# Band-score phase folded into the attention block: window products and the chunked token scatter on GpSimd, piecewise reductions between the VectorE row maxima

A Trainium2 kernel in raw Bass, reviewed for correctness before it was run.

## The reference

~~~python
import numpy as np
import jax
import jax.numpy as jnp
def _softmax(x, axis=-1):
    return jax.nn.softmax(x, axis=axis)
def _gelu(x):
    return jax.nn.gelu(x, approximate=True)
def _silu(x):
    return jax.nn.silu(x)
def _sigmoid(x):
    return jax.nn.sigmoid(x)
def _layernorm(x, axis=-1, eps=1e-05):
    m = jnp.mean(x, axis=axis, keepdims=True)
    v = jnp.var(x, axis=axis, keepdims=True)
    return (x - m) / jnp.sqrt(v + eps)
def _scatter_add(tgt, idx, src, axis=0):
    return tgt.at[idx].add(src)
def _segment_sum(src, seg, n):
    return jax.ops.segment_sum(src, seg, n)
kernel_name = 'mk_prb_d1_jaxref_r4_a04eaa'
def setup_inputs(seed: int=0):
    np.random.seed(seed)
    _w = jnp.asarray
    def _L0_attn_setup():
        import jax, jax.numpy as jnp
        import numpy as np
        B, L, E, H, WINDOW = (4, 256, 256, 16, 4)
        D = E // H
        SCALING = D ** (-0.5)
        def _get_relative_embeddings(emb, length):
            pad_length = max(length - (WINDOW + 1), 0)
            if pad_length > 0:
                emb = jnp.pad(emb, ((0, 0), (pad_length, pad_length), (0, 0)))
            start = max(WINDOW + 1 - length, 0)
            return emb[:, start:start + 2 * length - 1]
        def _rel_to_abs(x):
            bh, length, _ = x.shape
            x = jnp.pad(x, ((0, 0), (0, 0), (0, 1)))
            xf = x.reshape(bh, length * 2 * length)
            xf = jnp.pad(xf, ((0, 0), (0, length - 1)))
            xfin = xf.reshape(bh, length + 1, 2 * length - 1)
            return xfin[:, :length, length - 1:]
        def _abs_to_rel(x):
            bh, length, _ = x.shape
            x = jnp.pad(x, ((0, 0), (0, 0), (0, length - 1)))
            xf = x.reshape(bh, length * (2 * length - 1))
            xf = jnp.pad(xf, ((0, 0), (length, 0)))
            xfin = xf.reshape(bh, length, 2 * length)
            return xfin[:, :, 1:]
        key = jax.random.key(seed)
        ks = jax.random.split(key, 12)
        s = E ** (-0.5)
        return {'hidden_states': jax.random.normal(ks[0], (B, L, E), dtype=jnp.float32), 'Wq': jax.random.normal(ks[1], (E, E), dtype=jnp.float32) * s, 'bq': jnp.zeros((E,), dtype=jnp.float32), 'Wk': jax.random.normal(ks[2], (E, E), dtype=jnp.float32) * s, 'bk': jnp.zeros((E,), dtype=jnp.float32), 'Wv': jax.random.normal(ks[3], (E, E), dtype=jnp.float32) * s, 'bv': jnp.zeros((E,), dtype=jnp.float32), 'Wo': jax.random.normal(ks[4], (E, E), dtype=jnp.float32) * s, 'bo': jnp.zeros((E,), dtype=jnp.float32), 'emb_rel_k': jax.random.normal(ks[5], (1, 2 * WINDOW + 1, D), dtype=jnp.float32) * SCALING, 'emb_rel_v': jax.random.normal(ks[6], (1, 2 * WINDOW + 1, D), dtype=jnp.float32) * SCALING}
    _L0_attn_in = _L0_attn_setup()
    def _L0_ffn_setup():
        import jax, jax.numpy as jnp
        import numpy as np
        HIDDEN = 256
        FFN = 1024
        NUM_EXPERTS = 8
        TOP_K = 2
        BATCH, SEQ = (2, 512)
        key = jax.random.key(seed)
        ks = jax.random.split(key, 6)
        s_h = 1.0 / np.sqrt(HIDDEN)
        s_f = 1.0 / np.sqrt(FFN)
        return {'hidden_states': jax.random.normal(ks[0], (BATCH, SEQ, HIDDEN), jnp.float32), 'gate_w': jax.random.uniform(ks[1], (HIDDEN, NUM_EXPERTS), jnp.float32, -s_h, s_h), 'gate_b': jax.random.uniform(ks[2], (NUM_EXPERTS,), jnp.float32, -s_h, s_h), 'w1': jax.random.uniform(ks[3], (NUM_EXPERTS, HIDDEN, FFN), jnp.float32, -s_h, s_h), 'w3': jax.random.uniform(ks[4], (NUM_EXPERTS, HIDDEN, FFN), jnp.float32, -s_h, s_h), 'w2': jax.random.uniform(ks[5], (NUM_EXPERTS, FFN, HIDDEN), jnp.float32, -s_f, s_f)}
    _L0_ffn_in = _L0_ffn_setup()
    _d = {'L0_attn_hidden_states': _L0_attn_in['hidden_states'], 'L0_attn_Wq': _L0_attn_in['Wq'], 'L0_attn_bq': _L0_attn_in['bq'], 'L0_attn_Wk': _L0_attn_in['Wk'], 'L0_attn_bk': _L0_attn_in['bk'], 'L0_attn_Wv': _L0_attn_in['Wv'], 'L0_attn_bv': _L0_attn_in['bv'], 'L0_attn_Wo': _L0_attn_in['Wo'], 'L0_attn_bo': _L0_attn_in['bo'], 'L0_attn_emb_rel_k': _L0_attn_in['emb_rel_k'], 'L0_attn_emb_rel_v': _L0_attn_in['emb_rel_v'], 'L0_ffn_gate_w': _L0_ffn_in['gate_w'], 'L0_ffn_gate_b': _L0_ffn_in['gate_b'], 'L0_ffn_w1': _L0_ffn_in['w1'], 'L0_ffn_w3': _L0_ffn_in['w3'], 'L0_ffn_w2': _L0_ffn_in['w2']}
    _x0 = _d['L0_attn_hidden_states']
    _d['L0_attn_hidden_states'] = jax.random.normal(jax.random.fold_in(jax.random.key(seed), 1), (4, 1024, 256), dtype=_x0.dtype)
    del _x0
    return _d
def reference(L0_attn_hidden_states, L0_attn_Wq, L0_attn_bq, L0_attn_Wk, L0_attn_bk, L0_attn_Wv, L0_attn_bv, L0_attn_Wo, L0_attn_bo, L0_attn_emb_rel_k, L0_attn_emb_rel_v, L0_ffn_gate_w, L0_ffn_gate_b, L0_ffn_w1, L0_ffn_w3, L0_ffn_w2):
    def _L0_attn_ref(hidden_states, Wq, bq, Wk, bk, Wv, bv, Wo, bo, emb_rel_k, emb_rel_v):
        import jax, jax.numpy as jnp
        import numpy as np
        B, L, E, H, WINDOW = (4, 256, 256, 16, 4)
        D = E // H
        SCALING = D ** (-0.5)
        def _get_relative_embeddings(emb, length):
            pad_length = max(length - (WINDOW + 1), 0)
            if pad_length > 0:
                emb = jnp.pad(emb, ((0, 0), (pad_length, pad_length), (0, 0)))
            start = max(WINDOW + 1 - length, 0)
            return emb[:, start:start + 2 * length - 1]
        def _rel_to_abs(x):
            bh, length, _ = x.shape
            x = jnp.pad(x, ((0, 0), (0, 0), (0, 1)))
            xf = x.reshape(bh, length * 2 * length)
            xf = jnp.pad(xf, ((0, 0), (0, length - 1)))
            xfin = xf.reshape(bh, length + 1, 2 * length - 1)
            return xfin[:, :length, length - 1:]
        def _abs_to_rel(x):
            bh, length, _ = x.shape
            x = jnp.pad(x, ((0, 0), (0, 0), (0, length - 1)))
            xf = x.reshape(bh, length * (2 * length - 1))
            xf = jnp.pad(xf, ((0, 0), (length, 0)))
            xfin = xf.reshape(bh, length, 2 * length)
            return xfin[:, :, 1:]
        bsz, tgt_len, _ = hidden_states.shape
        def shape(t):
            return t.reshape(bsz, tgt_len, H, D).transpose(0, 2, 1, 3).reshape(bsz * H, tgt_len, D)
        q = shape((hidden_states @ Wq + bq) * SCALING)
        k = shape(hidden_states @ Wk + bk)
        v = shape(hidden_states @ Wv + bv)
        src_len = k.shape[1]
        attn_weights = jnp.einsum('btd,bsd->bts', q, k)
        rel_k = _get_relative_embeddings(emb_rel_k, src_len)
        rel_logits = jnp.einsum('btd,md->btm', q, rel_k[0])
        attn_weights = attn_weights + _rel_to_abs(rel_logits)
        attn_probs = jax.nn.softmax(attn_weights, axis=-1)
        attn_output = jnp.einsum('bts,bsd->btd', attn_probs, v)
        rel_v = _get_relative_embeddings(emb_rel_v, src_len)
        rel_weights = _abs_to_rel(attn_probs)
        attn_output = attn_output + jnp.einsum('btm,md->btd', rel_weights, rel_v[0])
        out = attn_output.reshape(bsz, H, tgt_len, D).transpose(0, 2, 1, 3).reshape(bsz, tgt_len, E)
        return out @ Wo + bo
    def _L0_ffn_ref(hidden_states, gate_w, gate_b, w1, w3, w2):
        import jax, jax.numpy as jnp
        import numpy as np
        HIDDEN = 256
        FFN = 1024
        NUM_EXPERTS = 8
        TOP_K = 2
        BATCH, SEQ = (2, 512)
        B, S, D = hidden_states.shape
        T = B * S
        x = hidden_states.reshape(T, D)
        logits = x @ gate_w + gate_b
        probs = jax.nn.softmax(logits.astype(jnp.float32), axis=-1)
        top_w, top_idx = jax.lax.top_k(probs, TOP_K)
        top_w = top_w / jnp.sum(top_w, axis=-1, keepdims=True)
        combine = jnp.zeros((T, NUM_EXPERTS), jnp.float32)
        combine = combine.at[jnp.arange(T)[:, None], top_idx].set(top_w)
        combine = combine.astype(x.dtype)
        h = jax.nn.silu(jnp.einsum('td,edf->tef', x, w1)) * jnp.einsum('td,edf->tef', x, w3)
        out_e = jnp.einsum('tef,efd->ted', h, w2)
        out = jnp.einsum('ted,te->td', out_e, combine)
        return out.reshape(B, S, D)
    x = L0_attn_hidden_states
    xn = _layernorm(x, axis=-1)
    x = x + _L0_attn_ref(xn, L0_attn_Wq, L0_attn_bq, L0_attn_Wk, L0_attn_bk, L0_attn_Wv, L0_attn_bv, L0_attn_Wo, L0_attn_bo, L0_attn_emb_rel_k, L0_attn_emb_rel_v) + _L0_ffn_ref(xn, L0_ffn_gate_w, L0_ffn_gate_b, L0_ffn_w1, L0_ffn_w3, L0_ffn_w2)
    return x
_drawn_inputs = setup_inputs
def setup_inputs(seed=0):
    import zlib
    import numpy as np
    out = dict(_drawn_inputs(seed))
    spreads = {'L0_attn_bq': (0.0, 0.8),
     'L0_attn_bk': (0.0, 0.8),
     'L0_attn_bv': (0.0, 0.1),
     'L0_attn_bo': (0.0, 0.1)}
    factors = {'L0_attn_emb_rel_k': 8.0, 'L0_attn_emb_rel_v': 8.0, 'L0_ffn_gate_b': 3.805}
    for name, (base, spread) in spreads.items():
        noise = np.random.default_rng([zlib.crc32(name.encode()), seed]).standard_normal(out[name].shape)
        drawn = base * np.exp(spread * noise) if base else spread * noise
        out[name] = jnp.asarray(drawn.astype(out[name].dtype))
    for name, factor in factors.items():
        out[name] = (out[name] * factor).astype(out[name].dtype)
    return out
~~~

## The kernel before

This version passed the check below.

Parts that the change does not touch are left out, as marked.

~~~python
import concourse.bass as bass
from concourse import mybir
from contextlib import ExitStack
F32 = mybir.dt.float32
BF16 = mybir.dt.bfloat16
ALU = mybir.AluOpType
ACT = mybir.ActivationFunctionType
AX = mybir.AxisListType
P = 128
NB, L, E = 4, 1024, 256
H, D = 16, 16
T = NB * L
NT = T // P
TB = L // P
KC = E // P
CH = 512
NC = T // CH
CT = CH // P
W = 4
NM = 2 * W + 1
HG = 4
NG = NB * H // HG
VW = 32
ROWS = 6 * D
MROWS = 2
BW = P + 2 * W
X = 8
F = 1024
FC = F // P
TS = 2 * P
NS = 2 * T // TS + X - 1
N_ZERO = NS * TS // P // 6
FAR = -1e30
EPS = 1e-5
Q_PARTS = (0, 0, 0, 1, 1, 2)
K_PARTS = (0, 1, 2, 0, 1, 0)
def after(eng, sem, value):
    if not (isinstance(value, int) and value <= 0):
        eng.wait_ge(sem, value)
def scratch(nc):
    def dram(name, shape, dt):
        return nc.dram_tensor(name, shape, dt, kind="Internal").ap()
# ... lines 43 to 53 left out
def norm_and_project(nc, c, dr, x, Wq, bq, Wk, bk, Wv, bv, rel_k, gate_w, gate_b, band, logits):
    with ExitStack() as ctx:
        def sb(name, shape, dt=F32):
            return ctx.enter_context(nc.sbuf_tensor("a_" + name, shape, dt))
        def ps(name, shape, dt=F32):
            return ctx.enter_context(nc.psum_tensor("a_" + name, shape, dt))
        def sem(name):
            return ctx.enter_context(nc.semaphore("a_" + name))
# ... lines 62 to 98 left out
        N_LOAD = 3 + 2 + 1 + 8 + 2
        RELW = NM * H
        RG = RELW + X
        with nc.Block() as block:
            @block.sync
            def _(sp):
                for n, src in (("q", Wq), ("k", Wk), ("v", Wv)):
                    sp.dma_start(w[n][:], src.rearrange("(k p) e -> p k e", p=P)).then_inc(w_in, 16)
                for i, src in enumerate((bq, bk)):
                    sp.dma_start(bcol[:, i, :], src.rearrange("(k p) -> p k", p=P),
                                 allow_slow_non_contiguous=True).then_inc(w_in, 16)
                sp.dma_start(bvb[:], bv.rearrange("(o e) -> o e", o=1).broadcast_to([P, E])).then_inc(w_in, 16)
                for h in range(8):
                    sp.dma_start(relk[h * D:(h + 1) * D, :], rel_k[0].rearrange("m d -> d m"),
                                 allow_slow_non_contiguous=True).then_inc(w_in, 16)
                sp.dma_start(gw[:], gate_w.rearrange("(k p) e -> p k e", p=P)).then_inc(w_in, 16)
                sp.dma_start(gb[:], gate_b.rearrange("(o e) -> o e", o=1).broadcast_to([P, X])).then_inc(w_in, 16)
                sp.wait_ge(const_ok, 1)
                for a in (dr["k"], dr["v"]):
                    for r in (0, W + T):
                        sp.dma_start(a[r:r + W, :], zpad[:]).then_inc(st_pad, 16)
                sp.dma_start(xt[:], x_v[0]).then_inc(x_in, 16)
                def chunk(b, u, more=True):
                    n = 2 * b + u
                    sp.wait_ge(xn_ok, n + 1)
                    if more:
                        sp.dma_start(xt[:], x_v[n + 1]).then_inc(x_in, 16)
                    sp.dma_start(rows_view(dr["xn"])[n], xn[:]).then_inc(st_xn, 16)
                    sp.wait_ge(v_out, n + 1)
                    sp.dma_start(rows_view(dr["v"], W)[n], vrow[:]).then_inc(st_v, 16)
                    sp.dma_start(rows_view(dr["vx"])[n], vx[:].rearrange("p i h v -> p i (h v)")).then_inc(st_v, 16)
                    sp.wait_ge(parts_ok, n + 1)
                    for j in range(6):
                        for a, (stack, parts) in enumerate(((dr["sq"], Q_PARTS), (dr["sk"], K_PARTS))):
                            for k in range(KC):
                                dst = stack[b, 2 * k:2 * k + 2, :, j * D:(j + 1) * D, u * CH:(u + 1) * CH].rearrange(
                                    "g h d c -> (g h) d c")
                                sp.dma_start(dst, part[parts[j]][:, a * KC + k, :]).then_inc(st_parts, 16)
                    sp.wait_ge(krow_ok, n + 1)
                    sp.dma_start(rows_view(dr["k"], W)[n], krow[:]).then_inc(st_rows, 16)
# ... lines 139 to 145 left out
                sp.wait_ge(st_pad, 64)
                sp.wait_ge(st_xn, 16 * NC)
                sp.wait_ge(st_v, 32 * NC)
                sp.wait_ge(st_parts, 16 * 24 * NC)
                sp.wait_ge(st_rows, 32 * NC)
            @block.gpsimd
            def _(pool):
# ... lines 153 to 165 left out
                nc.gpsimd.tensor_tensor(rk[:], relk[:].rearrange("p (m o) -> p m o", o=1).broadcast_to([P, NM, 8]),
                                        hmask[:].rearrange("p (o h) -> p o h", o=1).broadcast_to([P, NM, 8]),
                                        ALU.mult).then_inc(const_ok, 1)
            @block.vector
            def _(dve):
                dve.wait_ge(w_in, 16 * N_LOAD)
                dve.wait_ge(const_ok, 3)
                with dve.Fori(0, NC) as n:
                    STEPS = 4
# ... lines 175 to 262 left out
            def _(pe):
                pe.wait_ge(w_in, 16 * N_LOAD)
                pe.wait_ge(const_ok, 7)
                with pe.Fori(0, NC) as n:
# ... lines 267 to 288 left out
                    for a in range(2):
                        for i in range(CT):
                            for k in range(KC):
                                o = (i % 2) * E + k * P
                                last = nc.tensor.transpose(pqk[:, 2 * a + i // 2, o:o + P],
                                                           qkT[:, a * KC + k, i * P:(i + 1) * P], c["ident"][:])
                    last.then_inc(rows_ok, 1)
                    for i in range(CT):
                        for k in range(KC):
                            o = (i % 2) * RG + k * NM * 8
                            last = nc.tensor.matmul(pT[:, i // 2, o:o + NM * 8], qkT[:, k, i * P:(i + 1) * P],
                                                    rk[:].rearrange("p m h -> p (m h)"), start=True, stop=True)
                        o = (i % 2) * RG + RELW
                        for k in range(KC):
                            last = nc.tensor.matmul(pT[:, i // 2, o:o + X], xnT[:, k, i * P:(i + 1) * P], gw[:, k, :],
                                                    start=(k == 0), stop=(k == KC - 1))
                    last.then_inc(rel_ok, 1)
def band_scores(nc, c, dr, band, bmax):
    with ExitStack() as ctx:
        def sb(name, shape, dt=F32):
            return ctx.enter_context(nc.sbuf_tensor("b_" + name, shape, dt))
        def sem(name):
            return ctx.enter_context(nc.semaphore("b_" + name))
        BUF = 2
        q = sb("q", [P, BUF, E])
        ks = sb("ks", [P, BUF, NM * E])
        prod = sb("prod", [P, BUF, NM, H, D])
        dot = sb("dot", [P, BUF, NM * H])
        q_in = [sem(f"q_in{i}") for i in range(BUF)]
        mul_ok, sum_ok, chain = sem("mul_ok"), sem("sum_ok"), sem("chain")
        q_v = dr["q"].rearrange("(n p) e -> n p e", p=P)
        def windows(n):
            v = dr["k"][0:T, :].rearrange("(n p) e -> n p e", p=P)[n]
            return bass.AP(v.tensor, v.offset, [[E, P], [1, NM * E]])
        with nc.Block() as block:
            @block.sync
            def _(sp):
                def load(t, u):
                    sp.dma_start(q[:, u, :], q_v[t]).then_inc(q_in[u], 16)
                    sp.dma_start(ks[:, u, :], windows(t)).then_inc(q_in[u], 16)
                for u in range(BUF):
                    load(u, u)
                with sp.Fori(0, NT // BUF - 1) as r:
                    for u in range(BUF):
                        sp.wait_ge(mul_ok, BUF * r + u + 1)
                        load(BUF * r + BUF + u, u)
            @block.gpsimd
            def _(pool):
                with pool.Fori(0, NT // BUF) as r:
                    for u in range(BUF):
                        pool.wait_ge(q_in[u], 32 * r + 32)
                        pool.wait_ge(sum_ok, BUF * r)
                        nc.gpsimd.tensor_tensor(
                            prod[:, u].rearrange("p m h d -> p m (h d)"), ks[:, u, :].rearrange("p (m e) -> p m e", m=NM),
                            q[:, u:u + 1, :].broadcast_to([P, NM, E]), ALU.mult).then_inc(mul_ok, 1)
            @block.vector
            def _(dve):
                with dve.Fori(0, NT // BUF) as r:
                    for u in range(BUF):
                        t = r * BUF + u
                        dve.wait_ge(mul_ok, t + 1)
                        nc.vector.tensor_reduce(dot[:, u, :], prod[:, u].rearrange("p m h d -> p (m h) d"),
                                                AX.X, ALU.add).then_inc(sum_ok, 1)
                        dve.wait_ge(sum_ok, t + 1)
                        b = band[:, t, :, :].rearrange("p m h -> p (m h)")
                        nc.vector.tensor_tensor(b, b, dot[:, u, :], ALU.add).then_inc(chain, 1)
                        dve.wait_ge(chain, t + 1)
                        nc.vector.tensor_reduce(bmax[:, t, :], band[:, t, :, :].rearrange("p m h -> p h m"), AX.X, ALU.max)
def attention(nc, c, dr, bmax, neg, oa, dst, zero_out):
    XS = 2 * TB * HG
    QUOTA = 52
    B1, B2, BP = 3, 3, 3
    with ExitStack() as ctx:
        def sb(name, shape, dt=F32):
            return ctx.enter_context(nc.sbuf_tensor("t_" + name, shape, dt))
        def ps(name, shape, dt=F32):
            return ctx.enter_context(nc.psum_tensor("t_" + name, shape, dt))
        def sem(name):
            return ctx.enter_context(nc.semaphore("t_" + name))
        def sems(name):
            return [sem(f"{name}{i}") for i in range(2)]
        q1 = sb("q1", [P, 2, HG, L], BF16)
        k1 = sb("k1", [P, 2, HG, L], BF16)
        q2 = sb("q2", [P, 2, HG, L], BF16)
        k2 = sb("k2", [P, 2, HG, L], BF16)
        vx = sb("vx", [P, 2, TB, HG * VW])
        pr = sb("pr", [P, BP, HG, CH])
        mx = sb("mx", [P, HG, TB, 2])
        ma = sb("ma", [P, HG, TB])
        mb = sb("mb", [P, HG, TB])
        mparts = sb("mparts", [P, 4, HG, TB], BF16)
        mt = sb("mt", [2 * HG * TB, P], BF16)
        ot = sb("ot", [P, CH])
        xn = sb("xn", [P, NT, E])
        xn_in, sent = sem("xn_in"), sem("sent")
        s1 = ps("s1", [P, B1, CH])
        s2 = ps("s2", [P, B2, CH])
        po = ps("po", [P, CH])
        misc = ps("misc", [P, CH])
        in1, in2, vin, ones_ok = sems("in1_"), sems("in2_"), sems("vin"), sem("ones_ok")
        zeros_ok = sem("zeros_ok")
        s1_ok, mx_ok, chain, mparts_ok, mt_ps_ok, mt_ok, m_in = (
            sem("s1_ok"), sem("mx_ok"), sem("chain"), sem("mparts_ok"), sem("mt_ps_ok"), sem("mt_ok"), sem("m_in"))
        s2_ok, exp_ok, pv_ok, ot_ok, otT_ok, oa_ok = (
            sem("s2_ok"), sem("exp_ok"), sem("pv_ok"), sem("ot_ok"), sem("otT_ok"), sem("oa_ok"))
        sq = dr["sq"].rearrange("b g h r c -> (b g) r h c")
        sk = dr["sk"].rearrange("b g h r c -> (b g) r h c")
        vd = dr["vx"].rearrange("(b i p) (g v) -> b g p i v", p=P, i=TB, v=HG * VW)
        def turn(u, n, per_group):
            return (u * per_group + n) % 3
        def freed(g, u, n, per_group):
            return g * per_group + n - 2 + (1 if u == 0 and n < 2 else 0)
        def far_pieces(tile, half):
            a, b = max(tile * P - W, half * CH), min(tile * P + P + W, half * CH + CH)
            return [(a - half * CH, b - a, a - (tile * P - W))] if a < b else []
        with nc.Block() as block:
            @block.sync
            def _(sp):
                def load1(g, u):
                    for dst, src in ((q1, sq), (k1, sk)):
                        sp.dma_start(dst[0:ROWS, u], src[g]).then_inc(in1[u], 16)
                def load2(g, b, gg, u):
                    for dst, src in ((q2, sq), (k2, sk)):
                        sp.dma_start(dst[0:ROWS, u], src[g]).then_inc(in2[u], 16)
                    sp.dma_start(vx[:, u], vd[b, gg]).then_inc(vin[u], 16)
                def maximum(g, u):
                    sp.wait_ge(mt_ok, g + 1)
                    for j in range(MROWS):
                        sp.dma_start(q2[ROWS + j:ROWS + j + 1, u].rearrange("o h (i t) -> o (h i) t", t=P),
                                     mt[j * HG * TB:(j + 1) * HG * TB, :]).then_inc(m_in, 16)
                load1(0, 0)
                load1(1, 1)
                load2(0, 0, 0, 0)
                sp.dma_start(xn[:], dr["xn"].rearrange("(n p) e -> p n e", p=P)).then_inc(xn_in, 16)
                maximum(0, 0)
                load2(1, 0, 1, 1)
                def step(g, b2, g2, u, more1=True, more2=True):
                    if more1:
                        sp.wait_ge(s1_ok, XS * (g + 2))
                        load1(g + 3, 1 - u)
                    maximum(g + 1, 1 - u)
                    if more2:
                        sp.wait_ge(pv_ok, 2 * TB * (g + 1))
                        load2(g + 2, b2, g2, u)
                sp.wait_ge(s1_ok, XS)
                load1(2, 0)
                step(0, 0, 2, 0)
                step(1, 0, 3, 1)
                with sp.Fori(0, NB - 2) as r:
                    for v in range(4):
                        step(4 * r + 2 + v, r + 1, v, v % 2)
                step(10, 3, 0, 0)
                step(11, 3, 1, 1)
                step(12, 3, 2, 0)
                step(13, 3, 3, 1, more1=False)
                step(14, 0, 0, 0, more1=False, more2=False)
            @block.gpsimd
            def _(pool):
                for u in range(2):
                    nc.gpsimd.memset(k2[ROWS:ROWS + MROWS, u], 1.0).then_inc(ones_ok, 1)
                pool.wait_ge(zero_out, 16 * N_ZERO)
                pool.wait_ge(xn_in, 16)
                for t in range(NT):
                    for k in range(2):
                        nc.gpsimd.indirect_dma_start(
                            out=dr["xs"], out_offset=bass.IndirectOffsetOnAxis(ap=dst[:, t, k:k + 1], axis=0),
                            in_=xn[:, t, :], in_offset=None).then_inc(sent, 16)
                pool.wait_ge(sent, 32 * NT)
            @block.tensor
            def _(pe):
                def pass1(g, u, n):
                    h, i, half, bank = n // (2 * TB), n // 2 % TB, n % 2, turn(u, n, XS)
                    after(pe, mx_ok, freed(g, u, n, XS))
                    far = far_pieces(i, half)
                    last = nc.tensor.matmul(s1[:, bank, :], q1[0:ROWS, u, h, i * P:(i + 1) * P],
                                            k1[0:ROWS, u, h, half * CH:(half + 1) * CH], start=True, stop=not far)
                    for a, m, j in far:
                        last = nc.tensor.matmul(s1[:, bank, a:a + m], c["ident16"][:], c["far"][:, j:j + m],
                                                start=False, stop=True)
                    last.then_inc(s1_ok, 1)
                def pass2(g, u, n):
                    half, i, h, bank = n // (TB * HG), n // HG % TB, n % HG, turn(u, n, XS)
                    after(pe, exp_ok, freed(g, u, n, XS))
                    far = far_pieces(i, half)
                    last = nc.tensor.matmul(s2[:, bank, :], k2[0:ROWS + MROWS, u, h, i * P:(i + 1) * P],
                                            q2[0:ROWS + MROWS, u, h, half * CH:(half + 1) * CH],
                                            start=True, stop=not far)
# ... lines 476 to 496 left out
                def maximum_rows(g, outs):
                    pe.wait_ge(mparts_ok, g + 1)
                    after(pe, oa_ok, outs)
                    nc.tensor.transpose(misc[:, 0:P // 2].bitcast(BF16), mparts[:].rearrange("p j h i -> p (j h i)"),
                                        c["ident16"][:]).then_inc(mt_ps_ok, 1)
                def group(g, u, k, more=True, carried=True):
                    pe.wait_ge(in2[u], 32 * k)
                    pe.wait_ge(vin[u], 16 * k)
# ... lines 505 to 528 left out
                maximum_rows(0, 0)
                group(0, 0, 1, carried=False)
                with pe.Fori(0, NG // 2 - 1) as r:
                    group(2 * r + 1, 1, r + 1)
                    group(2 * r + 2, 0, r + 2)
                group(NG - 1, 1, NG // 2, more=False)
                values(NG - 1, 1, 2 * TB - 1)
                output_rows(NG - 1, 1, NG)
            @block.vector
            def _(dve):
                CHAIN = 4
                bmax_v = bmax[:].rearrange("p (b i) (g h) -> p b g h i", i=TB, h=HG)
                neg_v = neg[:].rearrange("p (b i) (g h) -> p b g h i", i=TB, h=HG)
                def maxima(b, v):
                    def link(ins, k):
                        ins.then_inc(chain, 1)
                        dve.wait_ge(chain, g * CHAIN + k)
                    g, u = NG // NB * b + v, v % 2
                    for n in range(XS):
                        dve.wait_ge(s1_ok, g * XS + n + 1)
                        nc.vector.reduce_max(mx[:, n // (2 * TB), n // 2 % TB, n % 2:n % 2 + 1],
                                             s1[:, turn(u, n, XS), :], AX.X).then_inc(mx_ok, 1)
                    dve.wait_ge(mx_ok, (g + 1) * XS)
                    link(nc.vector.tensor_tensor(ma[:], mx[:, :, :, 0], mx[:, :, :, 1], ALU.max), 1)
                    link(nc.vector.tensor_tensor(mb[:], ma[:], bmax_v[:, b, v], ALU.max), 2)
                    link(nc.vector.tensor_scalar(mparts[:, 0], mb[:], -1.0, None, ALU.mult), 3)
                    link(nc.vector.scalar_tensor_tensor(out=mparts[:, 1], in0=mb[:], scalar=-1.0, in1=mparts[:, 0],
                                                        op0=ALU.mult, op1=ALU.subtract), 4)
                    nc.vector.tensor_tensor(neg_v[:, b, v], mparts[:, 0], mparts[:, 1], ALU.add).then_inc(mparts_ok, 1)
                    dve.wait_ge(mt_ps_ok, g + 1)
                    after(dve, m_in, 16 * MROWS * g)
                    nc.vector.tensor_copy(mt[:], misc[0:2 * HG * TB, 0:P // 2].bitcast(BF16)).then_inc(mt_ok, 1)
                nc.vector.memset(mparts[:], 0.0).then_inc(zeros_ok, 1)
                dve.wait_ge(zeros_ok, 1)
                for v in range(NG // NB):
                    maxima(0, v)
                with dve.Fori(1, NB) as b:
                    for v in range(NG // NB):
                        maxima(b, v)
            @block.scalar
            def _(act):
                def copy_sums(g, half):
                    act.wait_ge(pv_ok, 2 * TB * g + TB * (half + 1))
                    after(act, otT_ok, 2 * g + half)
                    nc.scalar.copy(ot[:], po[:]).then_inc(ot_ok, 1)
                oa_v = oa[:].rearrange("p (b s i) (g h) v -> p b s g i h v", i=CT, s=2, h=HG)
                def keep_rows(b, v, half):
                    act.wait_ge(otT_ok, 2 * (NG // NB * b + v) + half + 1)
                    nc.scalar.copy(oa_v[:, b, half, v],
                                   misc[:].rearrange("p (i h v) -> p i h v", h=HG, v=VW)[:, :, :, 0:D + 1]).then_inc(oa_ok, 1)
                def exps(b, v, before=None):
                    g, u = NG // NB * b + v, v % 2
                    for n in range(XS):
                        k = n // HG
                        act.wait_ge(s2_ok, g * XS + n + 1)
                        if n % HG == 0:
                            after(act, pv_ok, freed(g, u, k, 2 * TB))
                        nc.scalar.activation(pr[:, turn(u, k, 2 * TB), n % HG], s2[:, turn(u, n, XS)], ACT.Exp).then_inc(exp_ok, 1)
                        if n == 3 and before:
                            copy_sums(g - 1, 1)
# ... lines 589 to 604 left out
def route(nc, c, dr, logits, dst, gates, table, zero, zero_out):
    I32 = mybir.dt.int32
    with ExitStack() as ctx:
        def sb(name, shape, dt=F32):
            return ctx.enter_context(nc.sbuf_tensor("r_" + name, shape, dt))
        def sem(name):
            return ctx.enter_context(nc.semaphore("r_" + name))
        KMAX = T // TS
# ... lines 613 to 639 left out
        pc = ctx.enter_context(nc.psum_tensor("r_pc", [P, NT * X], F32))
        pt = ctx.enter_context(nc.psum_tensor("r_pt", [P, NT * X], F32))
        made, chain, gap_ok, eg_ok, chosen_ok, count_ok, dst_ok = (
            sem("made"), sem("chain"), sem("gap_ok"), sem("eg_ok"), sem("chosen_ok"), sem("count_ok"), sem("dst_ok"))
        CONST = 7
# ... lines 645 to 648 left out
        with nc.Block() as block:
            @block.sync
            def _(sp):
                sp.wait_ge(made, CONST)
                v = dr["xs"].rearrange("(z p r) e -> z p (r e)", p=P, r=6)
                for i in range(N_ZERO):
                    sp.dma_start(v[i], zero[:]).then_inc(zero_out, 16)
            @block.gpsimd
            def _(pool):
# ... lines 658 to 672 left out
            def _(dve):
                count = [0]
                def then(ins):
                    count[0] += 1
                    ins.then_inc(chain, 1)
                    dve.wait_ge(chain, count[0])
                dve.wait_ge(made, CONST)
                then(nc.vector.tensor_scalar(iota_k[:], iota_i[:, 0:KMAX], float(TS), None, ALU.mult))
# ... lines 681 to 726 left out
                then(nc.vector.tensor_copy(table[:], tab[:]))
                nc.vector.tensor_copy(dst[:], where[:].rearrange("p k n -> p n k")).then_inc(dst_ok, 1)
            @block.scalar
            def _(act):
# ... lines 731 to 733 left out
            def _(pe):
                pe.wait_ge(made, CONST)
                pe.wait_ge(chosen_ok, 1)
                nc.tensor.matmul(pc[:], tri[:], chosen[:].rearrange("p n e -> p (n e)"), start=True, stop=True)
                nc.tensor.matmul(pt[:], ones[:], chosen[:].rearrange("p n e -> p (n e)"), start=True, stop=True).then_inc(count_ok, 1)
def finish_and_experts(nc, c, dr, x, Wo, bo, rel_v, band, neg, oa, w1, w3, w2, table):
    with ExitStack() as ctx:
        def sb(name, shape, dt=F32):
            return ctx.enter_context(nc.sbuf_tensor("e_" + name, shape, dt))
        def ps(name, shape, dt=F32):
            return ctx.enter_context(nc.psum_tensor("e_" + name, shape, dt))
        def sem(name):
            return ctx.enter_context(nc.semaphore("e_" + name))
        def sems(name):
            return [sem(f"{name}{i}") for i in range(2)]
        ST = TS // P
        LAG = 2
        PA = 3
# ... lines 752 to 769 left out
        TSLOTS = NT // 2
        HF = FC // 2
# ... lines 772 to 801 left out
        res = oa[:].rearrange("p n h v -> p n (h v)")[:, :, 0:E]
        def windows(n):
            v = dr["v"][0:T, :].rearrange("(n p) e -> n p e", p=P)[n]
            return bass.AP(v.tensor, v.offset, [[E, P], [1, NM * E]])
# ... lines 806 to 825 left out
        with nc.Block() as block:
            @block.sync
            def _(sp):
                def load(s, u):
                    ex = sp.value_load(table[0:1, bass.ds(s, 1)], min_val=0, max_val=X - 1)
                    sp.dma_start(xr[:, u], xs[s]).then_inc(x_in[u], 16)
                    sp.dma_start(w1s[:, u], w1[ex].rearrange("(k p) f -> p k f", p=P)).then_inc(w_in[u], 16)
                    sp.dma_start(w3s[:, u], w3[ex].rearrange("(k p) f -> p k f", p=P)).then_inc(w_in[u], 16)
                    sp.dma_start(w2s[:, u], w2[ex].rearrange("(k p) f -> p k f", p=P)).then_inc(w_in[u], 16)
                def load_tile(t, u):
                    sp.dma_start(vs[:, u].rearrange("p m e -> p (m e)"), windows(t)).then_inc(v_in[u], 16)
                    sp.dma_start(xt[:, u, :], x_v[t]).then_inc(v_in[u], 16)
                def slot(s, u, k, tiles=True):
                    if not isinstance(s, int) or 0 < s < NS - 1:
                        sp.wait_ge(y_ps, s)
# ... lines 841 to 848 left out
                sp.dma_start(wo[:], Wo.rearrange("(k p) e -> p k e", p=P)).then_inc(c_in, 16)
                sp.dma_start(bob[:], bo.rearrange("(o e) -> o e", o=1).broadcast_to([P, E])).then_inc(c_in, 16)
                for m in range(NM):
                    r = m % M0 * H
                    sp.dma_start(rv[r:r + H, m // M0, :], rel_v[0, m:m + 1, :].broadcast_to([H, D])).then_inc(c_in, 16)
                load(1, 1)
                slots(sp, slot)
            @block.gpsimd
            def _(pool):
# ... lines 858 to 860 left out
                def products(t, u, su, k):
# ... lines 862 to 868 left out
                    nc.gpsimd.tensor_tensor(
                        prod[:, u].rearrange("p m (h d) -> p (m h) d", d=D),
                        vs[:, u].rearrange("p m (h d) -> p (m h) d", d=D),
                        e[:, su, u, :].rearrange("p (q o) -> p q o", o=1).broadcast_to([P, NM * H, D]),
                        ALU.mult).then_inc(prod_ok, 1)
                def slot(s, u, k, tiles=True):
                    tiles = tiles and not (isinstance(s, int) and s >= TSLOTS)
                    if tiles:
# ... lines 877 to 892 left out
            def _(pe):
# ... lines 894 to 917 left out
                def exp_columns(t, j, s, u):
                    pe.wait_ge(e_ok, s + 1)
                    after(pe, ont_ok, t - 1)
                    nc.tensor.transpose(pcol[:, 0, 0:P], e[:, u, j, 0:P], c["ident"][:])
                    nc.tensor.transpose(pcol[0:R1, 0, P:2 * P], e[:, u, j, P:P + R1], c["ident"][:]).then_inc(et_ps_ok, 1)
                def relative(t, j):
                    pe.wait_ge(et_ok, t + 1)
# ... lines 925 to 927 left out
                    nc.tensor.matmul(prow[:, 0, :], eT1[:, j, :], rvm[0:R1, 1].rearrange("p h d -> p (h d)"),
                                     start=False, stop=True).then_inc(rv_ok, 1)
                def row_columns(t, j):
                    pe.wait_ge(on_ok, t + 1)
# ... lines 932 to 935 left out
                def project(t, j):
# ... lines 937 to 939 left out
                    last.then_inc(att_ok, 1)
                def slot(s, u, k, tiles=True):
                    first, final = isinstance(s, int) and s == 0, isinstance(s, int) and s == NS - 1
                    if first:
# ... lines 944 to 959 left out
                pe.wait_ge(c_in, 16 * (2 + NM))
                pe.wait_ge(chain, 2)
                slots(pe, slot)
            @block.scalar
            def _(act):
# ... lines 965 to 978 left out
                def keep_row_columns(t, j):
                    act.wait_ge(on_ps_ok, t + 1)
                    nc.scalar.copy(onT[:, j], pcol[:, 1, :].rearrange("p (k t) -> p k t", k=KC)).then_inc(ont_ok, 1)
                def slot(s, u, k, tiles=True):
                    first, final = isinstance(s, int) and s == 0, isinstance(s, int) and s == NS - 1
                    if first:
# ... lines 985 to 1000 left out
            def _(dve):
                BASE, STEPS = 2, 7
# ... lines 1003 to 1009 left out
                def link(ins):
                    ins.then_inc(chain, 1)
                def linked(t, k):
                    dve.wait_ge(chain, t * STEPS + BASE + k)
                def totals(t, j, u):
                    dve.wait_ge(prod_ok, t + 1)
# ... lines 1016 to 1023 left out
                def rows(t, j):
# ... lines 1025 to 1033 left out
                    nc.vector.tensor_tensor(on[:, j, :].rearrange("p (h d) -> p h d", d=D),
                                            o3[:].rearrange("p (h d) -> p h d", d=D),
                                            rz[:].rearrange("p (h o) -> p h o", o=1).broadcast_to([P, H, D]),
                                            ALU.mult).then_inc(on_ok, 1)
                def result(t, j):
                    dve.wait_ge(att_ok, t + 1)
                    nc.vector.tensor_tensor(res[:, t, :], prow[:, 1, :], xb[:, j, :], ALU.add).then_inc(res_ok, 1)
                def slot(s, u, k, tiles=True):
                    after(dve, y_ps, s - 1)
                    for f in range(FC):
                        dve.wait_ge(g_ok, s * FC + f + 1)
                        nc.vector.tensor_tensor(hT[:, u, f, :], sg[:, f % 2, :], pa[:, f % PA, 1, :], ALU.mult).then_inc(h_ok, 1)
                        stages(f, s, tiles, {
                            0: [(lambda t, j: totals(t, j, u if j == 0 else 1 - u), 1)],
# ... lines 1048 to 1052 left out
                dve.wait_ge(set_ok, 2)
                nc.vector.tensor_reduce(hsel[:], pick[:], AX.X, ALU.add).then_inc(chain, 1)
                dve.wait_ge(chain, 1)
                dve.wait_ge(c_in, 16 * (2 + NM))
                for k, rows_in in ((0, P), (1, R1)):
                    last = nc.vector.tensor_tensor(
                        rvm[0:rows_in, k], rv[0:rows_in, k, :].rearrange("p (o d) -> p o d", o=1).broadcast_to([rows_in, H, D]),
                        hsel[0:rows_in, :].rearrange("p (h o) -> p h o", o=1).broadcast_to([rows_in, H, D]), ALU.mult)
                last.then_inc(chain, 1)
                shifted(0)
                slots(dve, slot)
def combine(nc, c, dr, dst, gates, res, out):
    I32 = mybir.dt.int32
    with ExitStack() as ctx:
        def sb(name, shape, dt=F32):
            return ctx.enter_context(nc.sbuf_tensor("c_" + name, shape, dt))
        def sem(name):
            return ctx.enter_context(nc.semaphore("c_" + name))
        BUF = 4
# ... lines 1072 to 1077 left out
        with nc.Block() as block:
            @block.gpsimd
            def _(pool):
                for t in range(NT):
                    u = t % BUF
                    after(pool, o_ok, t - BUF + 1)
                    for k in range(2):
                        nc.gpsimd.indirect_dma_start(
                            out=y[:, u, k, :], out_offset=None, in_=dr["ys"],
                            in_offset=bass.IndirectOffsetOnAxis(ap=dst[:, t, k:k + 1], axis=0)).then_inc(y_in[u], 16)
            @block.vector
            def _(dve):
                with dve.Fori(0, NT // BUF) as r:
                    for u in range(BUF):
# ... lines 1092 to 1094 left out
                        nc.vector.scalar_tensor_tensor(out=half[:, u, :], in0=y[:, u, 0, :], scalar=gates[:, t, 0:1],
                                                       in1=res[:, t, :], op0=ALU.mult, op1=ALU.add).then_inc(part_ok, 1)
                        dve.wait_ge(part_ok, t + 1)
                        nc.vector.scalar_tensor_tensor(out=o[:, u, :], in0=y[:, u, 1, :], scalar=gates[:, t, 1:2],
                                                       in1=half[:, u, :], op0=ALU.mult, op1=ALU.add).then_inc(o_ok, 1)
            @block.sync
            def _(sp):
# ... lines 1102 to 1108 left out
def constants(nc, c):
    with ExitStack() as ctx:
        made = ctx.enter_context(nc.semaphore("const_made"))
# ... lines 1112 to 1135 left out
def build(nc, x, Wq, bq, Wk, bk, Wv, bv, Wo, bo, rel_k, rel_v, gate_w, gate_b, w1, w3, w2, out, stages=9):
    with ExitStack() as ctx:
        def sb(name, shape, dt=F32):
            return ctx.enter_context(nc.sbuf_tensor(name, shape, dt))
# ... lines 1140 to 1145 left out
        band = sb("band", [P, NT, NM, H])
        neg = sb("neg", [P, NT, H])
        oa = sb("oa", [P, NT, H, D + 1])
        dst = sb("dst", [P, NT, 2], mybir.dt.int32)
        gates = sb("gates", [P, NT, 2])
        table = sb("table", [1, NS], mybir.dt.int32)
        constants(nc, c)
        with ExitStack() as early:
            def sb_early(name, shape, dt=F32):
                return early.enter_context(nc.sbuf_tensor(name, shape, dt))
            bmax = sb_early("bmax", [P, NT, H])
            logits = sb_early("logits", [P, NT, X])
            norm_and_project(nc, c, dr, x, Wq, bq, Wk, bk, Wv, bv, rel_k, gate_w, gate_b, band, logits)
            if stages < 2: return
            zero = sb_early("zero", [P, 6 * E])
            zero_out = early.enter_context(nc.semaphore("zero_out"))
            route(nc, c, dr, logits, dst, gates, table, zero, zero_out)
            if stages == 2: return
            band_scores(nc, c, dr, band, bmax)
            attention(nc, c, dr, bmax, neg, oa, dst, zero_out)
            if stages < 4: return
        finish_and_experts(nc, c, dr, x, Wo, bo, rel_v, band, neg, oa, w1, w3, w2, table)
        combine(nc, c, dr, dst, gates, oa[:].rearrange("p n h v -> p n (h v)")[:, :, 0:E], out)
_INS = ['L0_attn_hidden_states', 'L0_attn_Wq', 'L0_attn_bq', 'L0_attn_Wk', 'L0_attn_bk', 'L0_attn_Wv', 'L0_attn_bv',
        'L0_attn_Wo', 'L0_attn_bo', 'L0_attn_emb_rel_k', 'L0_attn_emb_rel_v', 'L0_ffn_gate_w', 'L0_ffn_gate_b',
        'L0_ffn_w1', 'L0_ffn_w3', 'L0_ffn_w2']
def kernel(**inputs):
    import numpy as _np
    import concourse.bacc as _bacc
    from concourse.bass_utils import run_bass_kernel_spmd as _run
    nc = _bacc.Bacc("TRN2", target_bir_lowering=False, num_devices=1)
    arrays, args = {}, []
    for name in _INS:
        a = _np.ascontiguousarray(inputs[name])
        arrays[f"in_{name}_dram"] = a
        args.append(nc.dram_tensor(f"in_{name}_dram", a.shape, mybir.dt.from_np(a.dtype), kind="ExternalInput").ap())
    args.append(nc.dram_tensor("out_0_dram", (NB, L, E), F32, kind="ExternalOutput").ap())
# ... lines 1183 to 1186 left out
~~~

## The change

The separate `band_scores` phase is removed and its work is spread through `attention`. GpSimd loads q rows and nine-row k windows, multiplies them tile by tile, and pauses midway to scatter normalised tokens into `xs` from a two-slot chunk buffer instead of one full-size copy. VectorE reduces each product in three pieces, adds the result to `band`, and takes `bmax`, placing these steps between the row maxima so that every batch's tiles are ready when its first group needs them.

~~~diff
--- before.py
+++ after.py
@@ -302,61 +302,11 @@
                         for k in range(KC):
                             last = nc.tensor.matmul(pT[:, i // 2, o:o + X], xnT[:, k, i * P:(i + 1) * P], gw[:, k, :],
                                                     start=(k == 0), stop=(k == KC - 1))
                     last.then_inc(rel_ok, 1)
-def band_scores(nc, c, dr, band, bmax):
-    with ExitStack() as ctx:
-        def sb(name, shape, dt=F32):
-            return ctx.enter_context(nc.sbuf_tensor("b_" + name, shape, dt))
-        def sem(name):
-            return ctx.enter_context(nc.semaphore("b_" + name))
-        BUF = 2
-        q = sb("q", [P, BUF, E])
-        ks = sb("ks", [P, BUF, NM * E])
-        prod = sb("prod", [P, BUF, NM, H, D])
-        dot = sb("dot", [P, BUF, NM * H])
-        q_in = [sem(f"q_in{i}") for i in range(BUF)]
-        mul_ok, sum_ok, chain = sem("mul_ok"), sem("sum_ok"), sem("chain")
-        q_v = dr["q"].rearrange("(n p) e -> n p e", p=P)
-        def windows(n):
-            v = dr["k"][0:T, :].rearrange("(n p) e -> n p e", p=P)[n]
-            return bass.AP(v.tensor, v.offset, [[E, P], [1, NM * E]])
-        with nc.Block() as block:
-            @block.sync
-            def _(sp):
-                def load(t, u):
-                    sp.dma_start(q[:, u, :], q_v[t]).then_inc(q_in[u], 16)
-                    sp.dma_start(ks[:, u, :], windows(t)).then_inc(q_in[u], 16)
-                for u in range(BUF):
-                    load(u, u)
-                with sp.Fori(0, NT // BUF - 1) as r:
-                    for u in range(BUF):
-                        sp.wait_ge(mul_ok, BUF * r + u + 1)
-                        load(BUF * r + BUF + u, u)
-            @block.gpsimd
-            def _(pool):
-                with pool.Fori(0, NT // BUF) as r:
-                    for u in range(BUF):
-                        pool.wait_ge(q_in[u], 32 * r + 32)
-                        pool.wait_ge(sum_ok, BUF * r)
-                        nc.gpsimd.tensor_tensor(
-                            prod[:, u].rearrange("p m h d -> p m (h d)"), ks[:, u, :].rearrange("p (m e) -> p m e", m=NM),
-                            q[:, u:u + 1, :].broadcast_to([P, NM, E]), ALU.mult).then_inc(mul_ok, 1)
-            @block.vector
-            def _(dve):
-                with dve.Fori(0, NT // BUF) as r:
-                    for u in range(BUF):
-                        t = r * BUF + u
-                        dve.wait_ge(mul_ok, t + 1)
-                        nc.vector.tensor_reduce(dot[:, u, :], prod[:, u].rearrange("p m h d -> p (m h) d"),
-                                                AX.X, ALU.add).then_inc(sum_ok, 1)
-                        dve.wait_ge(sum_ok, t + 1)
-                        b = band[:, t, :, :].rearrange("p m h -> p (m h)")
-                        nc.vector.tensor_tensor(b, b, dot[:, u, :], ALU.add).then_inc(chain, 1)
-                        dve.wait_ge(chain, t + 1)
-                        nc.vector.tensor_reduce(bmax[:, t, :], band[:, t, :, :].rearrange("p m h -> p h m"), AX.X, ALU.max)
-def attention(nc, c, dr, bmax, neg, oa, dst, zero_out):
+def attention(nc, c, dr, band, bmax, neg, oa, dst, zero_out):
     XS = 2 * TB * HG
+    PIECES = 3
     QUOTA = 52
     B1, B2, BP = 3, 3, 3
     with ExitStack() as ctx:
         def sb(name, shape, dt=F32):
@@ -378,10 +328,15 @@
         mb = sb("mb", [P, HG, TB])
         mparts = sb("mparts", [P, 4, HG, TB], BF16)
         mt = sb("mt", [2 * HG * TB, P], BF16)
         ot = sb("ot", [P, CH])
-        xn = sb("xn", [P, NT, E])
-        xn_in, sent = sem("xn_in"), sem("sent")
+        xn = sb("xn", [P, 2, CT, E])
+        qw = sb("qw", [P, 2, E])
+        kw = sb("kw", [P, 2, NM * E])
+        prod = sb("prod", [P, NM, H * D])
+        dot = sb("dot", [P, NM * H])
+        xn_in, sent = sems("xn_in"), sems("sent")
+        win_in, mul_ok, sum_ok, band_ok, bmax_ok = sems("win_in"), sem("mul_ok"), sem("sum_ok"), sem("band_ok"), sem("bmax_ok")
         s1 = ps("s1", [P, B1, CH])
         s2 = ps("s2", [P, B2, CH])
         po = ps("po", [P, CH])
         misc = ps("misc", [P, CH])
@@ -418,9 +373,8 @@
                                      mt[j * HG * TB:(j + 1) * HG * TB, :]).then_inc(m_in, 16)
                 load1(0, 0)
                 load1(1, 1)
                 load2(0, 0, 0, 0)
-                sp.dma_start(xn[:], dr["xn"].rearrange("(n p) e -> p n e", p=P)).then_inc(xn_in, 16)
                 maximum(0, 0)
                 load2(1, 0, 1, 1)
                 def step(g, b2, g2, u, more1=True, more2=True):
                     if more1:
@@ -445,16 +399,49 @@
             @block.gpsimd
             def _(pool):
                 for u in range(2):
                     nc.gpsimd.memset(k2[ROWS:ROWS + MROWS, u], 1.0).then_inc(ones_ok, 1)
+                q_v = dr["q"].rearrange("(n p) e -> n p e", p=P)
+                k_v = dr["k"][0:T, :].rearrange("(n p) e -> n p e", p=P)
+                xn_v = dr["xn"].rearrange("(c i p) e -> c p i e", p=P, i=CT)
+                def load_window(t, u):
+                    pool.dma_start(qw[:, u, :], q_v[t]).then_inc(win_in[u], 16)
+                    v = k_v[t]
+                    pool.dma_start(kw[:, u, :], bass.AP(v.tensor, v.offset, [[E, P], [1, NM * E]])).then_inc(win_in[u], 16)
+                def window_products(t, u, k, more=True):
+                    pool.wait_ge(win_in[u], 32 * (k + 1))
+                    after(pool, sum_ok, PIECES * t)
+                    nc.gpsimd.tensor_tensor(prod[:], kw[:, u, :].rearrange("p (m e) -> p m e", m=NM),
+                                            qw[:, u:u + 1, :].broadcast_to([P, NM, E]), ALU.mult).then_inc(mul_ok, 1)
+                    if more:
+                        pool.wait_ge(mul_ok, t + 1)
+                        load_window(t + 2, u)
+                load_window(0, 0)
+                load_window(1, 1)
+                window_products(0, 0, 0)
+                window_products(1, 1, 0)
+                with pool.Fori(1, TB) as r:
+                    for u in range(2):
+                        window_products(2 * r + u, u, r)
                 pool.wait_ge(zero_out, 16 * N_ZERO)
-                pool.wait_ge(xn_in, 16)
-                for t in range(NT):
-                    for k in range(2):
-                        nc.gpsimd.indirect_dma_start(
-                            out=dr["xs"], out_offset=bass.IndirectOffsetOnAxis(ap=dst[:, t, k:k + 1], axis=0),
-                            in_=xn[:, t, :], in_offset=None).then_inc(sent, 16)
-                pool.wait_ge(sent, 32 * NT)
+                for n in range(NC):
+                    for m in (0, 1) if n == 0 else (n + 1,):
+                        if m < NC:
+                            after(pool, sent[m % 2], 2 * CT * 16 * (m // 2))
+                            pool.dma_start(xn[:, m % 2], xn_v[m]).then_inc(xn_in[m % 2], 16)
+                    pool.wait_ge(xn_in[n % 2], 16 * (n // 2 + 1))
+                    for i in range(CT):
+                        for k in range(2):
+                            nc.gpsimd.indirect_dma_start(
+                                out=dr["xs"], out_offset=bass.IndirectOffsetOnAxis(ap=dst[:, n * CT + i, k:k + 1], axis=0),
+                                in_=xn[:, n % 2, i, :], in_offset=None).then_inc(sent[n % 2], 16)
+                with pool.Fori(TB, 2 * TB - 1) as r:
+                    for u in range(2):
+                        window_products(2 * r + u, u, r)
+                window_products(NT - 2, 0, NT // 2 - 1, more=False)
+                window_products(NT - 1, 1, NT // 2 - 1, more=False)
+                for u in range(2):
+                    pool.wait_ge(sent[u], 16 * NT)
             @block.tensor
             def _(pe):
                 def pass1(g, u, n):
                     h, i, half, bank = n // (2 * TB), n // 2 % TB, n % 2, turn(u, n, XS)
@@ -538,19 +525,45 @@
             def _(dve):
                 CHAIN = 4
                 bmax_v = bmax[:].rearrange("p (b i) (g h) -> p b g h i", i=TB, h=HG)
                 neg_v = neg[:].rearrange("p (b i) (g h) -> p b g h i", i=TB, h=HG)
+                def window(t, piece):
+                    M = NM // PIECES
+                    if piece < PIECES:
+                        dve.wait_ge(mul_ok, t + 1)
+                        nc.vector.tensor_reduce(
+                            dot[:, piece * M * H:(piece + 1) * M * H],
+                            prod[:, piece * M:(piece + 1) * M, :].rearrange("p m (h d) -> p (m h) d", d=D),
+                            AX.X, ALU.add).then_inc(sum_ok, 1)
+                    elif piece == PIECES:
+                        dve.wait_ge(sum_ok, PIECES * (t + 1))
+                        scores = band[:, t, :, :].rearrange("p m h -> p (m h)")
+                        nc.vector.tensor_tensor(scores, scores, dot[:], ALU.add).then_inc(band_ok, 1)
+                    else:
+                        dve.wait_ge(band_ok, t + 1)
+                        nc.vector.tensor_reduce(bmax[:, t, :], band[:, t, :, :].rearrange("p m h -> p h m"),
+                                                AX.X, ALU.max).then_inc(bmax_ok, 1)
                 def maxima(b, v):
                     def link(ins, k):
                         ins.then_inc(chain, 1)
                         dve.wait_ge(chain, g * CHAIN + k)
                     g, u = NG // NB * b + v, v % 2
+                    if isinstance(b, int) and g == 0:
+                        beside = {8 * i + o: (i, p) for i in range(TB) for p, o in enumerate((2, 3, 4, 6, 7))}
+                    elif v > 0 and isinstance(b, int) and b == NB - 1:
+                        beside = {}
+                    else:
+                        tile = TB * b + (TB + 2 * (v - 1) if v > 0 else TB - 2)
+                        beside = {4 + 28 * i + 4 * p: (tile + i, p) for i in range(2) for p in range(PIECES + 2)}
                     for n in range(XS):
+                        if n in beside:
+                            window(*beside[n])
                         dve.wait_ge(s1_ok, g * XS + n + 1)
                         nc.vector.reduce_max(mx[:, n // (2 * TB), n // 2 % TB, n % 2:n % 2 + 1],
                                              s1[:, turn(u, n, XS), :], AX.X).then_inc(mx_ok, 1)
                     dve.wait_ge(mx_ok, (g + 1) * XS)
                     link(nc.vector.tensor_tensor(ma[:], mx[:, :, :, 0], mx[:, :, :, 1], ALU.max), 1)
+                    dve.wait_ge(bmax_ok, TB * (b + 1))
                     link(nc.vector.tensor_tensor(mb[:], ma[:], bmax_v[:, b, v], ALU.max), 2)
                     link(nc.vector.tensor_scalar(mparts[:, 0], mb[:], -1.0, None, ALU.mult), 3)
                     link(nc.vector.scalar_tensor_tensor(out=mparts[:, 1], in0=mb[:], scalar=-1.0, in1=mparts[:, 0],
                                                         op0=ALU.mult, op1=ALU.subtract), 4)
@@ -561,11 +574,13 @@
                 nc.vector.memset(mparts[:], 0.0).then_inc(zeros_ok, 1)
                 dve.wait_ge(zeros_ok, 1)
                 for v in range(NG // NB):
                     maxima(0, v)
-                with dve.Fori(1, NB) as b:
+                with dve.Fori(1, NB - 1) as b:
                     for v in range(NG // NB):
                         maxima(b, v)
+                for v in range(NG // NB):
+                    maxima(NB - 1, v)
             @block.scalar
             def _(act):
                 def copy_sums(g, half):
                     act.wait_ge(pv_ok, 2 * TB * g + TB * (half + 1))
@@ -1160,10 +1175,9 @@
             zero = sb_early("zero", [P, 6 * E])
             zero_out = early.enter_context(nc.semaphore("zero_out"))
             route(nc, c, dr, logits, dst, gates, table, zero, zero_out)
             if stages == 2: return
-            band_scores(nc, c, dr, band, bmax)
-            attention(nc, c, dr, bmax, neg, oa, dst, zero_out)
+            attention(nc, c, dr, band, bmax, neg, oa, dst, zero_out)
             if stages < 4: return
         finish_and_experts(nc, c, dr, x, Wo, bo, rel_v, band, neg, oa, w1, w3, w2, table)
         combine(nc, c, dr, dst, gates, oa[:].rearrange("p n h v -> p n (h v)")[:, :, 0:E], out)
 _INS = ['L0_attn_hidden_states', 'L0_attn_Wq', 'L0_attn_bq', 'L0_attn_Wk', 'L0_attn_bk', 'L0_attn_Wv', 'L0_attn_bv',
~~~

## The check

The check is the build for the chip, then a run in the instruction-level simulator with its race detector on. The run must end, and the outputs must be finite and agree with the reference within bounds. The ways it can end:

A. it passes
B. a data race: two accesses to the same memory (SBUF, PSUM or DRAM) that nothing orders, a PSUM bank conflict among them
C. a semaphore race: a wait that different increments can meet, or an increment or clear that is not ordered with a wait and can change what the wait sees
D. deadlock or hang: instructions wait on each other for ever, whether the build finds the cycle, the simulator stops, or the run times out
E. NaN or inf turns up in an output or on the way
F. wrong values: finite, but they differ from the reference by more than the check allows
G. a read of memory that was never written or still holds another tile's data, or an access out of bounds
H. the build refuses the kernel: no space, an operand or instruction that the hardware rules do not allow, or a check of the builder such as low-precision accumulation
I. the chip stops the program with an error

## The review, before the run

Constants: NT=32, TB=8, NB=4, NG=16, XS=64, CT=4, NC=8, NM=9, PIECES=3.

**Tile schedule on VectorE.**
- Group 0 handles tiles 0–7 at n = 8i+{2,3,4,6,7}, with a last slot of 63.
- For v>0 and b<3, `tile` is 8b+8+2(v-1), which gives 8b+8 to 8b+13 over three groups.
- For v=0 and b≥1, `tile` is 8b+6, which gives 8b+6 and 8b+7.
- The slots `4 + 28 * i + 4 * p` are 4..20 and 32..48, with no collision and all below 64.
- Batch 3 with v>0 has none. Peeling `maxima(NB - 1, v)` makes `b` an int, so that branch is taken.
- All 32 tiles occur once, in order. By the end of group 4b, `bmax_ok` has reached 8(b+1), which meets `dve.wait_ge(bmax_ok, TB * (b + 1))`.

**`prod`, one slot.** GpSimd writes tile t after `after(pool, sum_ok, PIECES * t)`, so all three reductions of tile t-1 have finished. VectorE reads after `mul_ok` ≥ t+1. Safe both ways.

**`dot`, `band`, `bmax`.**
- The add waits for `sum_ok` ≥ 3(t+1), and the max waits for `band_ok` ≥ t+1.
- That second wait also retires the read of `dot` before tile t+1 overwrites it.
- Each piece covers 3 offsets × 16 heads = 48 columns, so three pieces fill all 144.

**`qw`/`kw`, two slots.** `window_products` waits for `win_in[u]` ≥ 32(k+1), which needs both DMAs. It reloads the slot only after `pool.wait_ge(mul_ok, t + 1)`. The ranges are 0–1, 2–15 (r=1..7), 16–29 (r=8..14), then 30 and 31 with `more=False`. Loads end exactly at tile 31. The last window ends at row 4103, inside the T+2W padded rows of `k`.

**`xn`, two slots of four tiles.** Chunk m reuses its slot after `sent[m % 2]` ≥ 128(m//2). All eight scatters of the earlier chunk on that parity were issued before this wait, so only their full completion meets it. The load wait is 16(n//2+1), with one load in flight per parity. The layout `(c i p) e -> c p i e` matches `dst[:, n * CT + i]`. The final count is 4×8×16 = 512 = 16·NT per parity. Scatter over zeroed `xs` is still gated by `zero_out`.

**Deadlock.**
- GpSimd waits only for DMAs, its own products and earlier VectorE reductions.
- Product 15 needs `sum_ok` ≥ 45, reached in group 4. The scatter follows, then product 16, which VectorE needs in group 5.
- That can stall VectorE and, behind it, TensorE, but nothing in the scatter waits on either engine.
- The ones memset still comes first on GpSimd.

**Phase boundary.** `route` is now followed directly by `attention`. The removed phase ended in a `bmax` reduction with no increment, which `attention` then read, so the earlier passing version already relied on the Block boundary for completion. The DRAM stores of `q`, `k` and `xn` are waited for at the end of the projection block.

**SBUF, the place that deserves least trust.**
- Per-partition bytes in `attention` outside the changed tensors come to about 101,376.
- The old `xn` was 32,768. The new set is 8,192 + 2,048 + 18,432 + 9,216 + 576 = 38,464.
- Persistent and early tensors (`band` 18,432, `oa` 34,816, `zero` 6,144, the rest small) come to about 67,400, with hidden constants at about 2 KiB.
- The total is about 207,200 bytes. The Trainium skill's SBUF page gives roughly 208 KiB usable, or 212,992 bytes. About 5.7 KB remains.
- The older version already needed about 201,500 bytes, so a 192 KiB limit is excluded.

**Dynamic operands.** DRAM offsets and band indices built from loop variables were already used this way on SP and VectorE. Issuing the dynamic loads from GpSimd is new here, but no cast or transpose is involved.

**Numerics and PSUM.** The products, sums and fp32 dtypes are the same as before, since each 16-element dot is still one reduction. The bank turns for `s1`, `s2`, `po` and `misc` are unchanged. `xn`, `dot` and `prod` are fully written before any read.

Chances: A 82%, B 4%, C 3%, D 3%, E 0.5%, F 1.5%, G 1%, H 4.5%, I 0.5%.

Forecast: A

## The result

The version failed with a data race.

~~~text
RaceCondition: Serialization hazard (Pool instruction with Q7 core 0 writing SBUF partitions 96-111 then Pool instruction with Q7 core 6 writing SBUF partitions 96-111): the earlier instruction is Pool instruction #32 and engine Pool is only synchronized with Pool instructions through #30 when the current instruction issues; two Q7 cores both reading, or both writing, the same 16 SBUF partitions at the same time can corrupt data and hang the Pool engine (seen on trn2 hardware). Make the Pool engine wait for the earlier instruction's completion before it issues the current one.
Earlier instruction:
I-1669 :  PL Memset out=[dt.bfloat16@t_k2_set+790528:[[8192, 2], [1, 4096]]] mode=Const constant=16256  update:S[t_ones_ok]++1
Current instruction:
I-1675 :  PL TensorTensor wait:S[t_win_in0]>=32 out=[dt.float32@t_prod_set:[[2304, 128], [1, 2304]]] in=[dt.float32@t_kw_set:[[4608, 128], [1, 2304]], dt.float32@t_qw_set:[[512, 128], [0, 9], [1, 256]]] op=AluOpType.mult  update:S[t_mul_ok]++1
~~~

## The repair

A later version passed the same check. Against the failing version:

~~~diff
--- before.py
+++ after.py
@@ -394,18 +394,19 @@
                 step(10, 3, 0, 0)
                 step(11, 3, 1, 1)
                 step(12, 3, 2, 0)
                 step(13, 3, 3, 1, more1=False)
                 step(14, 0, 0, 0, more1=False, more2=False)
             @block.gpsimd
             def _(pool):
                 for u in range(2):
                     nc.gpsimd.memset(k2[ROWS:ROWS + MROWS, u], 1.0).then_inc(ones_ok, 1)
+                pool.wait_ge(ones_ok, 2)
                 q_v = dr["q"].rearrange("(n p) e -> n p e", p=P)
                 k_v = dr["k"][0:T, :].rearrange("(n p) e -> n p e", p=P)
                 xn_v = dr["xn"].rearrange("(c i p) e -> c p i e", p=P, i=CT)
                 def load_window(t, u):
                     pool.dma_start(qw[:, u, :], q_v[t]).then_inc(win_in[u], 16)
                     v = k_v[t]
                     pool.dma_start(kw[:, u, :], bass.AP(v.tensor, v.offset, [[E, P], [1, NM * E]])).then_inc(win_in[u], 16)
                 def window_products(t, u, k, more=True):
                     pool.wait_ge(win_in[u], 32 * (k + 1))
~~~

## Why

The two instructions in the message do not touch the same bytes. They touch the same block of 16 SBUF partitions from two different Q7 cores, with nothing ordering one before the other.

**The earlier instruction.** It comes from `nc.gpsimd.memset(k2[ROWS:ROWS + MROWS, u], 1.0).then_inc(ones_ok, 1)`.
- `ROWS` is 6 × 16 = 96 and `MROWS` is 2, so it writes partitions 96 and 97.
- A row of `k2` holds 2 × 4 × 1024 = 8192 elements. The printed offset 790528 is 96 × 8192 + 4096, so this is the memset for `u` = 1.
- The message assigns its writes to Q7 core 0. That fits lanes counted from the instruction's start partition.

**The later instruction.** It is the product in `window_products`, which writes `prod[:]` on all 128 partitions.
- Its wait is `S[t_win_in0]>=32`, so `u` = 0 and `k` = 0. Only the call `window_products(0, 0, 0)` gives that, so it is the product of tile 0.
- It starts at partition 0, so partitions 96–111 are the seventh block of sixteen, which is core 6.

**What stands between them.** The Pool code issues both memsets, then the four DMAs of `load_window(0, 0)` and `load_window(1, 1)`, then this product. `after(pool, sum_ok, PIECES * t)` has value 0 for t = 0, and `after` emits no wait for an integer of 0 or less.

That leaves `pool.wait_ge(win_in[u], 32 * (k + 1))`. It reports that the loads of `qw` and `kw` have landed and says nothing about the memset. The memset raises `ones_ok`, but no printed Pool line of the failing version waits on it. Hence "only synchronized with Pool instructions through #30" while the memset is #32.

Program order on GpSimd does not close the gap. The Trainium skill's "GPSIMD Engine Reference" says consecutive Pool instructions are no barrier between Q7 cores, and that each core starts its share of the next one when its own share is done. Core 6 has no share of a two-partition memset by the message's assignment, so program order alone would let it begin the product while core 0 is still writing.

**Why the older version passed.** Its Pool code in `attention` had the same memsets, but only waits and indirect DMAs followed them. The 128-partition product sat in `band_scores`, in a separate Block that came before. Moving the product behind the memset created the pair.

**The repair.** One line is added after the memsets, `pool.wait_ge(ones_ok, 2)`. Each memset adds 1, so 2 means that both have completed, and no later Pool instruction issues before that. This is the ordering the message asks for, so it is a cure and not a way round the check. The repair has no other line.

The repaired version passes with the rest of the change untouched. So the tile schedule, the chunked scatter and the piecewise reductions needed no alteration for this check.

The evidence does not settle how often the two cores would really overlap, since the four window DMAs are also issued by the Pool engine in between. Reordering the code so that the memsets share no block with a running product was not run.

## On a chip

Possibly yes: the tool message says that two Q7 cores both writing the same 16 partitions at the same time can corrupt data and hang the Pool engine, and that this was seen on trn2 hardware. That rests on the message alone; this kernel was not run on a chip, and whether its timing would bring the overlap about is not shown.

## The review in hindsight

The sentence nearest the fault is "The ones memset still comes first on GpSimd." It was written under deadlock, and for deadlock it holds; what is missing is any step that asks whether the memset has completed before the first product starts. The memset's partitions were never compared with those of the Pool instruction that now follows it.

The review also went buffer by buffer. It cleared `prod`, `qw`, `kw` and `xn`, and never listed `k2`. A check by buffer cannot find this fault, because the two writes go to different tensors.

The code showed the ingredients: `k2[ROWS:ROWS + MROWS, u]` is two partitions starting at 96, `prod[:]` is all 128, the only effective Pool wait between the memsets and the first product is on `win_in`, and `ones_ok` is raised by Pool but not waited for in its printed lines. The GPSIMD page's warning about consecutive Pool instructions was a reason to ask about the pair, but it does not settle it: by that page's mapping, partitions 96–111 belong to core 6 in both instructions. That page words the hazard as a read of what another core wrote; the write-against-write form, and the count of cores from the start partition, appear only in the tool message.

The schedule, the semaphore counts and the SBUF budget, which the review trusted least, are not contradicted: the repaired version keeps all of them and passes. B was given 4%.

## What to carry to other kernels

When work moves onto GpSimd, list every pair of Pool compute instructions that now has no wait for the earlier one's completion between them, whatever DMAs or other waits stand there, and compare their start partitions as well as their bytes. An instruction that starts at a partition other than 0 can put a different Q7 core on a 16-partition block than a full 128-partition instruction does. Make Pool wait for the earlier instruction's completion, for example on its own completion semaphore or with an explicit drain; a wait on a DMA that Pool issued in between, with no such wait before it, does not count as that completion.
